# A change to a kernel

A Trainium2 kernel in raw Bass. Each change is traced through the code before it is run; then its result is given, and at the end why.

## The inputs

From the reference program:

~~~python
kernel_name = 'mk_sandwich_d1_jaxref_r8_2a0493'
~~~

The reference program's inputs, by name, type and shape:

~~~text
L0_attn_x: float32 [4, 512, 256]
L0_attn_Wq: float32 [2048, 256]
L0_attn_Wkv: float32 [256, 256]
L0_attn_Wkvh: float32 [32, 256]
L0_attn_Wg: float32 [32, 256]
L0_attn_Wout: float32 [256, 2048]
L0_ffn_router: float32 [256, 8]
L0_ffn_w_up_gate: float32 [8, 256, 352]
L0_ffn_w_down: float32 [8, 176, 256]
L0_ffn_shared_w_up_gate: float32 [256, 1408]
L0_ffn_shared_w_down: float32 [704, 256]
~~~

## The kernel

This version passes the check below. Parts that the changes do not touch are left out, as marked.

~~~python
from contextlib import ExitStack
import numpy as np
import concourse.bass as bass
from concourse import mybir
F32 = mybir.dt.float32
F32R = mybir.dt.float32r
BF16 = mybir.dt.bfloat16
U32 = mybir.dt.uint32
ALU = mybir.AluOpType
ACT = mybir.ActivationFunctionType
AX = mybir.AxisListType
P = 128
EPS = 1e-5
NT = 4
ROW_AT = [0, 128, 384, 768]
COL_AT = [0, 512, 896, 1152]
PACKED = 1280
S_BANKS = [[3], [2, 0], [1]]
PT_BANKS = [[0], [1, 3], [2]]
def s_slot(nt):
    return {3: (0, 0), 2: (1, 0), 0: (1, 384), 1: (2, 0)}[nt]
def pt_slot(mt):
    return {0: (0, 0), 1: (1, 0), 3: (1, 384), 2: (0, 0)}[mt]
def decoder_layer(nc, x, wq, w0, wout, cos_t, sin_t, ident, causal, before, iota8,
                  router, w_up, w_dn, sw_up, sw_dn, out, dims):
    B, SEQ, H, D, E, NE, NS, CAP, HID, SHID = dims
# ... lines 27 to 30 left out
    UNITS = H * B
    H2 = HID - P
    UPW = 3 * P - (P - 64 - H2)
    SCALE = float(1.0 / np.sqrt(D))
# ... lines 35 to 62 left out
    with ExitStack() as ctx:
        def sem(name):
            return ctx.enter_context(nc.semaphore(name))
        ps = [ctx.enter_context(nc.psum_tensor(f"ps{i}", [P, 512], F32)) for i in range(8)]
        ps_qo = ps[0]
        ps_s = [ps[1], ps[2], ps[3]]
        ps_pt = [ps[4], ps[5]]
        ps_acc = [ps[6], ps[7]]
        slab0 = -(-nc.sbuf_base // 32) * 32
        KB = 1024
        SLAB = 207 * KB
        ctx.enter_context(nc.sbuf_tensor("slab", [P, SLAB // 4], F32))
        def place(name, at, shape, dt=F32):
            return nc.alloc_sbuf_tensor_at(name, [P] + list(shape), dt, offset=slab0 + at)
        X_AT, XT_HI, XT_LO, Y_AT = 0, 16 * KB, 32 * KB, 48 * KB
        R1 = 64 * KB
        R2 = R1 + 40 * KB
        PT_AT = R2 + 72 * KB
# ... lines 81 to 94 left out
        q_sw = place("q_sw", Y_AT, [SEQ])
        q_cos = place("q_cos", Y_AT + 2 * KB, [SEQ])
        kh_row = place("kh_row", Y_AT + 4 * KB, [2, SEQ])
        q_hi = place("q_hi", Y_AT + 8 * KB, [2, SEQ], F32R)
        k_hi = place("k_hi", Y_AT + 12 * KB, [2, SEQ], F32R)
        PLAIN = 2
        q_rot = place("q_rot", Y_AT + 8 * KB, [PLAIN, SEQ])
        kh = place("kh", Y_AT + 12 * KB, [PLAIN, SEQ])
# ... lines 103 to 111 left out
        k_lo = place("k_lo", R2 + 44 * KB, [2, SEQ], F32R)
# ... lines 113 to 117 left out
        pt = place("pt", PT_AT, [2, PACKED])
        rope_sb = place("rope_sb", ROPE, [2 * SEQ])
        cos_sb, sin_sb = rope_sb[:, 0:SEQ], rope_sb[:, SEQ:2 * SEQ]
# ... lines 121 to 126 left out
        k_sw = place("k_sw", R2 + 42 * KB, [SEQ])
# ... lines 128 to 153 left out
        def split_view(n, at=0):
# ... lines 155 to 158 left out
        at = R2
# ... lines 160 to 169 left out
        at = R2 + 32 * KB
# ... lines 171 to 189 left out
        vcol = small("vcol", [TPB, B * H])
# ... lines 191 to 207 left out
        id_in, rope_in, consts_in, w0_in = sem("id_in"), sem("rope_in"), sem("consts_in"), sem("w0_in")
# ... lines 209 to 213 left out
        dve_c = sem("dve_c")
        w0_hi_ready, w0_split, rt_hi_ready, consts_made = (
            sem("w0_hi_ready"), sem("w0_split"), sem("rt_hi_ready"), sem("consts_made"))
# ... lines 217 to 236 stand in the diff
        var2_ready, rstd2_ready, std2_ready, shift_ready = (
            sem("var2_ready"), sem("rstd2_ready"), sem("std2_ready"), sem("shift_ready"))
        xn2_ready, out_normed = sem("xn2_ready"), sem("out_normed")
# ... lines 240 to 264 left out
        def head(i):
            return i % H
        def batch(i):
            return i // H
# ... lines 269 to 283 left out
        def xg_src(bank):
            return ps[2][:, 0:EO * P].rearrange("p (o n) -> p o n", o=EO) if bank == 2 else ps[bank][:]
# ... lines 286 to 289 left out
        GATE_BANK, KEY_BANK, VALUE_BANK = [2, 4, 5, 6], [1, 5, 6, 7], [7, 6, 7, 6]
# ... lines 291 to 308 left out
        def scatters_of(b, i):
            at = [route_step(b) + n for n in SCATTER_AT]
            return [m for m in range(2 * TPB) if at[m] == i or (i == UNITS and at[m] >= UNITS)]
        LOGIT_BANK = [None, None, 4, 6]
        TOKEN_AT = [(3, SPARE_AT), (3, SPARE_AT), (6, 0), (7, 0)]
# ... lines 314 to 335 left out
        def _(sp):
# ... lines 337 to 351 left out
                                     wout[d * WCH:(d + 1) * WCH].rearrange("h d e -> d h e")).then_inc(wo_in[d], 16)
            sp.wait_ge(hc_ready, 1)
# ... lines 354 to 361 stand in the diff
            def spread_inverse(i):
                sp.wait_ge(inv_ready, i + 1)
# ... lines 364 to 372 left out
            def load_shared(part):
                for n, a, at, p_, a2, at2, w in RUNS:
                    if p_ == part:
                        wide, wide2 = min(P, SHID - a * P), SHW[part][a2]
                        src = sw_up[n][:, :, 2 * P * a:2 * P * a + 2 * wide].rearrange("p o (k w) -> p o k w", k=2)
                        dst = sw_raw[part][:, :, 2 * P * a2:2 * P * a2 + 2 * wide2].rearrange("p o (k w) -> p o k w", k=2)
                        for o in range(EO):
                            sp.dma_start(dst[:, o, :, at2:at2 + w], src[:, o, :, at:at + w]).then_inc(sw_in, 16)
# ... lines 381 to 385 left out
            for i in range(UNITS):
# ... lines 387 to 392 left out
                if i + 5 < UNITS:
# ... lines 394 to 400 left out
                if i + 2 < UNITS:
                    spread_inverse(i + 2)
            sp.wait_ge(proj_psum, UNITS)
# ... lines 404 to 449 left out
        def _(act):
            act.dma_start(x_sb[:, 2:TPB, :], x_v[0, :, 2:TPB, :]).then_inc(x_in_rest, 16)
# ... lines 452 to 458 stand in the diff
            def normalize_x(b):
                act.wait_ge(xshift_ready, b)
                if b >= 2:
                    act.wait_ge(xt_psum, (b - 1) * EO)
                for t in range(TPB):
                    g = b * TPB + t
                    act.activation(xn[:, b % 2, t, :], x_sb[:, g, :], ACT.Identity, scale=rstd[:, g:g + 1],
                                   bias=shift[:, g:g + 1]).then_inc(xn_ready, 1)
            def head_of(b):
                for o in range(EO):
                    act.wait_ge(xt_psum, b * EO + o + 1)
                    act.copy(xt_hi[:, o, tok(b)], ps[TURN_BANKS[b][o]][:]).then_inc(xt_hi_ready, 1)
            def gates_of(b):
                act.wait_ge(gate_psum, b + 1)
                rows, src = slice(2 * H * b, 2 * H * (b + 1)), ps[GATE_BANK[b]]
                if b:
                    act.copy(kvh_t[rows, :], src[0:2 * H, :])
                    act.copy(f_t[rows, :], src[2 * H:4 * H, :]).then_inc(gate_copied, 1)
                else:
                    act.activation(f_t[rows, :], src[2 * H:4 * H, :], ACT.Sigmoid).then_inc(gate_copied, 1)
            def sigmoids():
# ... lines 480 to 491 stand in the diff
            def head_of_wq(h0, h1):
                act.wait_ge(wq_in[h0 // WCH], 16)
                act.copy(wq_hi[:, h0:h1, :, :].rearrange("p h o d -> p (h o d)"),
                         wq_raw[:, h0:h1, :].rearrange("p h n -> p (h n)")).then_inc(wq_hi_ready, 1)
# ... lines 496 to 507 stand in the diff
                    act.wait_ge(max_ready, 3 * i + (k + 1))
                    if i >= 2:
                        act.wait_ge(pt_psum, 3 * (i - 1))
                    for nt in tiles:
                        bank, at = s_slot(nt)
                        w = P * (nt + 1)
                        ins = act.activation(prob[:, i % 2, ROW_AT[nt]:ROW_AT[nt] + w], ps_s[bank][:, at:at + w], ACT.Exp,
                                             scale=-1.0, bias=neg_max[:, i % 2, nt:nt + 1], accum_out=row_sum[:, i % 2, nt:nt + 1])
                    ins.then_inc(exp_ready, 1)
            def first_turned(i):
                act.wait_ge(pt_psum, 3 * i + 1)
                if i >= 2:
                    act.wait_ge(o_psum, i - 1)
# ... lines 521 to 526 stand in the diff
                    act.wait_ge(s_psum, 3 * (i - 1))
                act.copy(k_hi[:, i % 2, :], kh_row[:, i % 2, :]).then_inc(kh_hi_ready, 1)
            def head_of_queries(i):
                act.wait_ge(q_sum_ready, i + 1 - PLAIN)
                if i >= 2:
                    act.wait_ge(s_psum, 3 * (i - 1))
                act.copy(q_hi[:, i % 2, :], q_sw[:]).then_inc(q_hi_ready, 1)
            def head_of_output(i):
# ... lines 535 to 537 left out
                act.copy(o_hi[:, i % 2, :], o_t[:]).then_inc(o_hi_ready, 1)
            def x_normed(b, tiles=range(TPB)):
                act.wait_ge(shift_ready, b + 1)
                if b == 0:
                    act.wait_ge(kh_scaled, 2 * H - PLAIN)
                elif b == 1:
                    act.wait_ge(rows_known, 1)
                    act.wait_ge(o_psum, 2 * H)
                else:
                    act.wait_ge(q_psum, UNITS)
                for t in tiles:
                    g = b * TPB + t
                    act.activation(xn2_tile(g), x_sb[:, g, :], ACT.Identity, scale=rstd[:, g:g + 1],
                                   bias=shift[:, g:g + 1]).then_inc(xn2_ready, 1)
            def head_of_quarter(b, n):
# ... lines 553 to 555 left out
                act.copy(xt_hi[:, o, at:at + 2 * P], ps_s[SPARE][:, SPARE_AT:SPARE_AT + 2 * P]).then_inc(xt_hi_ready, 1)
            def half_of_logits(b, half):
                act.wait_ge(logit_psum, 2 * b + half + 1)
                act.wait_ge(o_psum, H * (b + 2))
                act.copy(logit_rows[b][0:32, half * 2 * P:(half + 1) * 2 * P], ps_s[SPARE][0:32, SPARE_AT:SPARE_AT + 2 * P]) \
                    .then_inc(logit_copied, 1)
            def turned_head(b):
                for o in range(EO):
                    act.wait_ge(xt_psum, halves(b, o + 1))
                    act.copy(xt_hi[:, o, tok(b)], ps[turn_bank(b, o)][:]).then_inc(xt_hi_ready, 1)
# ... lines 566 to 570 left out
            def logits_copied(g):
                act.wait_ge(logit_psum, logit_parts(g))
                act.copy(logit_rows[g][0:32, :], ps[LOGIT_BANK[g]][0:32, :]).then_inc(logit_copied, 1)
            def factors_as_columns(k):
                act.wait_ge(vcol_psum, k + 1)
                if k:
                    src = ps[5][:].rearrange("p (m b c) -> p m b c", m=TPB, b=B)[:, :, 1:, H:]
                    act.copy(vcol[:, :, H:].rearrange("p m (b h) -> p m b h", b=B - 1), src).then_inc(vcol_ready, 1)
                else:
                    src = ps[6][:, 0:TPB * 2 * H].rearrange("p (m c) -> p m c", m=TPB)[:, :, H:]
                    act.copy(vcol[:, :, 0:H], src).then_inc(vcol_ready, 1)
# ... lines 582 to 584 left out
            act.copy(w0_hi[:], w0_raw[:]).then_inc(w0_hi_ready, 1)
            head_of_wq(0, WCH)
            head_of(0)
# ... lines 588 to 610 stand in the diff
            head_of(3)
            for h in range(WO_FIRST):
# ... lines 613 to 626 stand in the diff
                if i + 3 < UNITS:
                    head_of_keys(i + 3)
                if wq_head(i) is not None:
                    head_of_wq(wq_head(i), wq_head(i) + 1)
                if i == UNITS - 1:
# ... lines 632 to 635 left out
                if i + 2 < UNITS:
                    exps(i + 2, [0])
                if i + 3 < UNITS:
# ... lines 639 to 641 left out
                if i + 2 < UNITS:
                    exps(i + 2, [1, 2])
                if i == UNITS - 2:
                    x_normed(ROUTED)
                head_of_output(i)
                for b, n in routes(i):
                    if 0 <= n < 4:
                        head_of_quarter(b, n)
                    elif 4 <= n < 6:
                        half_of_logits(b, n - 4)
            def first_sum(j):
                for half in range(2):
                    act.wait_ge(sy_psum, 2 * j + half + 1)
                    t = j * TPB + 2 * half
                    act.copy(y_sb[:, t:t + 2, :].rearrange("p t e -> p (t e)"), ps[6 + half][:]).then_inc(sy_taken, 1)
# ... lines 657 to 670 left out
            def expert_head(e):
                for k, (bank, dst) in enumerate(XG_BANKS):
                    act.wait_ge(xg_psum, 3 * e + (k + 1))
                    act.copy(xg_dst(xg_hi, dst), xg_src(bank)).then_inc(xg_hi_ready, 1)
            def expert_steps(e0, last):
                for r in range(2):
# ... lines 677 to 687 left out
                    for k, (t0, n) in enumerate(YO_BANKS):
                        act.wait_ge(yo_psum, 3 * e + (k + 1))
                        act.copy(yo[:, t0:t0 + n, :], ps[6 + k % 2][:, 0:n * E]).then_inc(yo_ready, 1)
            def down_head(e, r):
                act.wait_ge(dn_in[r], 8 * (e - r) + 16)
                act.copy(dn_hi, dn_sb[:, r, 0, :])
                act.copy(dn2_both[0:LO, :], dn_sb[0:LO, r, 1, :])
                act.copy(dn2_both[LO:LO + H2, :], dn_sb[0:H2, r, 1, :]).then_inc(dn_hi_ready, 1)
# ... lines 696 to 701 left out
            for n, (t0, t1) in enumerate(LAST_LN):
# ... lines 703 to 707 left out
                for t in range(t0, t1):
                    act.activation(y_sb[:, t, :], y_sb[:, t, :], ACT.Identity, scale=rstd[:, t:t + 1],
                                   bias=out_shift[:, t:t + 1]).then_inc(out_normed, 1)
        @block.tensor
        def _(pe):
            pe.wait_ge(id_in, 16)
            def turn_x(b):
# ... lines 715 to 718 left out
                if b == 3:
                    pe.wait_ge(k_cos_ready, 3)
# ... lines 721 to 729 left out
            def gates(b):
                pe.wait_ge(w0_split, 1)
                pe.wait_ge(xt_lo_ready, (b + 1) * EO)
                if b == 2:
                    pe.wait_ge(k_cos_ready, 2)
                project_rows(ps[GATE_BANK[b]][:], slice(2 * P, 3 * P), b).then_inc(gate_psum, 1)
            def keys(b):
# ... lines 737 to 739 left out
                project_rows(ps[KEY_BANK[b]][:], slice(0, P), b).then_inc(k_psum, 1)
# ... lines 741 to 748 left out
            def turn_factors(k):
                pe.wait_ge(hc_ready, k + 1)
                bank, n = (5, 2 * H * B) if k else (6, 2 * H)
                if not k:
                    pe.wait_ge(v_ready, 2)
                for mt in range(TPB):
                    ins = pe.transpose(ps[bank][:, mt * n:(mt + 1) * n], hc_t[0:n, mt * P:(mt + 1) * P], id_f[0:n, 0:n])
# ... lines 756 to 762 stand in the diff
                if i < H:
                    pe.wait_ge(wq_ready, wq_part(i) + 1)
                h, b = head(i), batch(i)
                three_pass(pe, ps_qo[:], lambda o: wq_hi[:, h, o, :], lambda o: wq_lo[:, h, o, :],
# ... lines 767 to 773 stand in the diff
                    if i:
                        pe.wait_ge(exp_ready, 3 * (i - 1) + (k + 1))
                    for nt in tiles:
                        bank, at = s_slot(nt)
                        w = P * (nt + 1)
                        qs = slice(nt * P, (nt + 1) * P)
                        passes = ((q_rot, kh),) if i < PLAIN else ((q_hi, k_hi), (q_hi, k_lo), (q_lo, k_hi))
                        for j, (q_, k_) in enumerate(passes):
                            ins = pe.matmul(ps_s[bank][:, at:at + w], q_[:, r, qs], k_[:, r, 0:w],
                                            start=(nt == tiles[0] and j == 0),
                                            stop=(nt == tiles[-1] and j == len(passes) - 1))
                    ins.then_inc(s_psum, 1)
            def turn_probs(i, groups):
# ... lines 787 to 795 stand in the diff
                        pe.wait_ge(pt_first_ready, i + 1)
                    for mt in PT_BANKS[k]:
                        bank, at = pt_slot(mt)
                        for nt in range(mt, NT):
                            src = ROW_AT[nt] + mt * P
                            dst = at + (nt - mt) * P
                            ins = pe.transpose(ps_pt[bank][:, dst:dst + P], prob[:, i % 2, src:src + P], id_f[:])
# ... lines 803 to 815 stand in the diff
                                        start=(mt == 0), stop=(mt == PT_BANKS[-1][-1]))
                ins.then_inc(o_psum, 1)
            def gather_output(i):
                h, b, r = head(i), batch(i), i % 2
# ... lines 820 to 832 left out
            def turn(b):
                pe.wait_ge(xn2_ready, (b + 1) * TPB)
                if b == ROUTED:
                    pe.wait_ge(exp_ready, 3 * UNITS)
# ... lines 837 to 853 left out
            def spare_free(i):
                for b, n in routes(i):
                    if 0 < n <= 4:
                        pe.wait_ge(xt_lo_ready, quarters(b, n))
                    elif 4 < n <= 6:
                        pe.wait_ge(logit_copied, 2 * b + n - 4)
                    elif n == TURN_LOGITS + 1:
                        pe.wait_ge(token_taken, b + 1)
                    elif n == POSITIONS + 1:
                        pe.wait_ge(pos_taken, b + 1)
            def route_piece(i):
                spare_free(i)
                for b, n in routes(i):
                    if 0 <= n < 10 and i + 2 < UNITS:
# ... lines 868 to 870 left out
                    elif 4 <= n < 6:
                        half_of_logits(b, n - 4)
                    elif n == TURN_LOGITS:
                        turn_logits(b)
                    elif n == POSITIONS:
# ... lines 876 to 880 left out
            def turn_logits(g):
                pe.wait_ge(logit_copied, logit_parts(g))
                bank, at = TOKEN_AT[g]
                for t in range(TPB):
                    ins = pe.transpose(ps[bank][:, at + t * 32:at + (t + 1) * 32], logit_rows[g][0:32, t * P:(t + 1) * P],
# ... lines 886 to 902 left out
            pe.wait_ge(k_cos_ready, 1)
# ... lines 904 to 920 left out
            for i in range(UNITS):
                if i:
                    turn_probs(i, [0, 1])
                if i + 2 < UNITS:
# ... lines 925 to 927 left out
                if i + 2 < UNITS:
                    scores(i + 2, [2])
                if i == UNITS - 1:
# ... lines 931 to 934 left out
                if i == 1:
                    pe.wait_ge(v_ready, B)
                    pe.wait_ge(k_cos_ready, B)
                if i:
                    gather_output(i - 1)
                if i + 4 < UNITS:
                    queries(i + 4)
            gather_output(UNITS - 1)
# ... lines 943 to 1050 left out
        def _(dve):
# ... lines 1052 to 1063 left out
            def stats_of_x(b):
# ... lines 1065 to 1073 left out
                if b:
                    done(ins)
                    dve.tensor_scalar(neg_mean[:, ts], mv[:, ts, 0], -1.0, None, ALU.mult)
# ... lines 1077 to 1079 left out
            def normalize_first():
                dve.wait_ge(std_ready, 1)
                done(dve.reciprocal(rstd[:, 0:TPB], std[:, 0:TPB]))
                for t in range(TPB):
                    dve.tensor_scalar(xn[:, 0, t, :], x_sb[:, t, :], mv[:, t, 0:1], rstd[:, t:t + 1],
                                      ALU.subtract, ALU.mult).then_inc(xn_ready, 1)
            def rest_of(b):
                for o in range(EO):
# ... lines 1088 to 1097 stand in the diff
                n = 2 * H * B if k else 2 * H
                dve.wait_ge(f_ready, 1) if k else dve.wait_ge(gate_copied, 1)
                dve.memset(fcum_t[0:n, 0:1], 1.0)
                done(dve.tensor_tensor_scan(fcum_t[0:n, 1:SEQ], f_t[0:n, 0:SEQ - 1], ones_t[0:n, 0:SEQ - 1], 1.0,
                                            ALU.mult, ALU.mult))
            def scaled_gates(k):
                n = 2 * H * B if k else 2 * H
                done(dve.tensor_tensor(kvh_t[0:n, :], kvh_t[0:n, :] if k else ps[GATE_BANK[0]][0:n, :], fcum_t[0:n, :], ALU.mult))
            def sums_of_gates(k):
                n = 2 * H * B if k else 2 * H
                if k:
# ... lines 1109 to 1116 stand in the diff
                    dve.wait_ge(s_psum, 3 * i + (k + 1))
                    for nt in S_BANKS[k]:
                        bank, at = s_slot(nt)
                        s_ = ps_s[bank][:, at:at + P * (nt + 1)]
                        ins = dve.tensor_tensor_reduce(s_, s_, causal_row[:, (NT - 1 - nt) * P:], 1.0, BIG, ALU.add, ALU.min,
# ... lines 1122 to 1142 stand in the diff
                if i:
                    dve.wait_ge(o_lo_ready, i)
                dve.tensor_tensor(o_t[:], ps_qo[:], inv_row[:, i % 2, :], ALU.mult).then_inc(o_ready, 1)
# ... lines 1146 to 1152 left out
            def rest_of_wo(h):
                dve.wait_ge(wo_hi_ready, h + 1)
                dve.tensor_tensor(wo_lo[:, h, :], wo_raw[:, h, :], wo_hi[:, h, :].bitcast(F32), ALU.subtract) \
# ... lines 1156 to 1160 left out
            def tile_stats(t0, t1, src):
                for t in range(t0, t1):
                    ins = dve.bn_stats(stats[:, t, :], src(t))
# ... lines 1164 to 1175 left out
            def normalize_y(b, t):
                dve.wait_ge(rstd2_ready, 2 * b + 1)
                g = b * TPB + t
                dve.tensor_scalar(y_tile(b, t), y_tile(b, t), mv[:, g, 0:1], rstd[:, g:g + 1],
                                  ALU.subtract, ALU.mult).then_inc(y_n_ready, 1)
# ... lines 1181 to 1183 left out
            def shift_of(ts, shift):
                dve.scalar_tensor_tensor(shift[:, ts], mv[:, ts, 0], -1.0, rstd[:, ts], ALU.mult, ALU.mult) \
# ... lines 1186 to 1189 left out
            def rest_of_turned(b):
                for o in range(EO):
                    dve.wait_ge(xt_hi_ready, halves(b, o + 1))
                    dve.tensor_tensor(xt_lo[:, o, tok(b)], ps[turn_bank(b, o)][:], xt_hi[:, o, tok(b)].bitcast(F32),
                                      ALU.subtract).then_inc(xt_lo_ready, 1)
            def split_shared(n):
# ... lines 1196 to 1199 left out
                dve.tensor_tensor(sw_lo, sw_raw[n], sw_hi.bitcast(F32), ALU.subtract).then_inc(sw_split, 1)
            def first_scaled_keys(i):
                dve.wait_ge(kh_row_in[i], 16)
                dve.wait_ge(kt_ready, 1)
                dve.tensor_tensor(kh[:, i, :], kt[:, tok(0)], kh_row[:, i, :], ALU.mult).then_inc(kh_ready, 1)
            def rest_of_quarter(b, n):
# ... lines 1206 to 1208 left out
                dve.tensor_tensor(xt_lo[:, o, at:at + 2 * P], ps_s[SPARE][:, SPARE_AT:SPARE_AT + 2 * P],
                                  xt_hi[:, o, at:at + 2 * P].bitcast(F32), ALU.subtract).then_inc(xt_lo_ready, 1)
            def best_experts(g):
                logit, top, top_at = tables[g][0:3]
                dve.wait_ge(token_psum, g + 1)
                bank, at = TOKEN_AT[g]
                turned = ps[bank][:, at:at + TPB * 32].rearrange("p (t c) -> p t c", t=TPB)
# ... lines 1216 to 1223 left out
            def choose(g):
                logit, top, top_at, top_f, oh = tables[g][0:5]
                ins = dve.tensor_tensor(gap[:, group_tiles(g)], top[:, :, 1], top[:, :, 0], ALU.subtract)
# ... lines 1227 to 1234 left out
                ins = dve.tensor_tensor_scan(counts[g][:].rearrange("p e t -> p (e t)"),
                                             same_expert[:].rearrange("p e t -> p (e t)"),
                                             chosen[g][:].rearrange("p e t -> p (e t)"), 0.0, ALU.mult, ALU.add)
# ... lines 1238 to 1242 left out
            def find_slots(g):
# ... lines 1244 to 1249 left out
                for k in range(2):
                    ins = dve.tensor_tensor(pos_oh[:, k, :, :], oh[:, k, :, :], pos_sb[:], ALU.mult)
# ... lines 1252 to 1254 left out
                dve.scalar_tensor_tensor(slot[:], expert_of, float(CAP), pos[:, :, ts], ALU.mult, ALU.add)
                done(dve.tensor_scalar(keep[:, :, ts], pos[:, :, ts], float(CAP), None, ALU.is_lt))
                done(dve.scalar_tensor_tensor(slot_in[:], keep[:, :, ts], -SKIP, slot[:], ALU.mult, ALU.add))
                dve.tensor_scalar(at_in[:, :, ts], slot_in[:], SKIP, None, ALU.add).then_inc(slots_ready, 1)
                done(dve.tensor_scalar(pos[:, :, ts], pos[:, :, ts], float(CAP - 1), None, ALU.min))
                dve.scalar_tensor_tensor(at_out[:, :, ts], expert_of, float(CAP), pos[:, :, ts], ALU.mult, ALU.add) \
                    .then_inc(rows_known, 1)
            stats_of_x(0)
            normalize_first()
# ... lines 1264 to 1288 stand in the diff
            for h in range(WO_FIRST):
                rest_of_wo(h)
            for i in range(UNITS):
# ... lines 1292 to 1297 left out
                if i + 1 < UNITS:
# ... lines 1299 to 1313 left out
                for b, n in routes(i):
                    if 1 <= n < 5:
                        rest_of_quarter(b, n - 1)
                    elif n == TURN_LOGITS + 1:
                        if b:
                            dve.wait_ge(kh_scaled, 3 * H - PLAIN)
                        best_experts(b)
                    elif n == TURN_LOGITS + 2:
                        choose(b)
                    elif n == POSITIONS + 1:
                        find_slots(b)
# ... lines 1325 to 1346 stand in the diff
                for i in tiles:
                    w, n = SHW[j // B][i], SHG[j // B][i]
# ... lines 1349 to 1351 left out
                    dve.tensor_tensor(s_hid[0:w, j % 2, i, :], s_sg[0:w, i, :], ups, ALU.mult).then_inc(s_hid_ready, 1)
# ... lines 1353 to 1389 left out
            done(dve.tensor_tensor(cw[:, 1, :], cw[:, 0, :], egap[:], ALU.mult))
            done(dve.tensor_tensor(cw[:], cw[:], keep[:], ALU.mult))
            def expert_rest(e):
                for k, (bank, o) in enumerate(XG_BANKS):
                    dve.wait_ge(xg_hi_ready, 3 * e + (k + 1))
                    dve.tensor_tensor(xg_dst(xg_lo, o), xg_src(bank), xg_dst(xg_hi, o).bitcast(F32),
                                      ALU.subtract).then_inc(xg_ready, 1)
            def expert_steps(e0, last):
                for r in range(2):
                    e = e0 + r
                    for c in range(2):
# ... lines 1401 to 1404 left out
                        dve.tensor_tensor(hid[:, c, :], sg[:, c, :], ps[4][:, 0:HC], ALU.mult).then_inc(gu_free, 1)
# ... lines 1406 to 1408 left out
                        dve.tensor_tensor(hid_lo[:, cs], hid[:, c, :], hid_hi[:, cs].bitcast(F32),
                                          ALU.subtract).then_inc(hid_ready, 1)
                        dve.wait_ge(silu_ready, 2 * m + 2)
                        dve.tensor_tensor(hid2[0:H2, c, :], sg2[0:H2, c, :], ps[5][64:64 + H2, 0:HC],
                                          ALU.mult).then_inc(gu_free, 1)
# ... lines 1414 to 1416 left out
                        dve.tensor_tensor(hid2_both[LO:LO + H2, cs], hid2[0:H2, c, :],
                                          hid2_both[0:H2, cs].bitcast(F32), ALU.subtract).then_inc(hid_ready, 1)
# ... lines 1419 to 1429 left out
            def routed_sum(pair):
                for k in range(2):
                    for t in range(2 * pair, 2 * pair + 2):
# ... lines 1433 to 1436 left out
                        dve.scalar_tensor_tensor(y_sb[:, t, :], got[:, g % GR, :], cw[:, k, t:t + 1], y_sb[:, t, :],
                                                 ALU.mult, ALU.add).then_inc(got_used, 1)
# ... lines 1439 to 1472 left out
        def _(pool):
# ... lines 1474 to 1476 left out
            pool.tensor_tensor(w0_lo[:], w0_raw[:], w0_hi[:].bitcast(F32), ALU.subtract).then_inc(w0_split, 1)
            def rest_of_wq(h0, h1):
                pool.wait_ge(wq_hi_ready, wq_part(h0) + 1)
                hs = slice(h0, h1)
                pool.tensor_tensor(wq_lo[:, hs, :, :].rearrange("p h o d -> p (h o d)"),
                                   wq_raw[:, hs, :].rearrange("p h n -> p (h n)"),
                                   wq_hi[:, hs, :, :].bitcast(F32).rearrange("p h o d -> p (h o d)"),
                                   ALU.subtract).then_inc(wq_ready, 1)
            def inverse_std(b):
# ... lines 1486 to 1489 left out
                pool.tensor_tensor(shift[:, ts], neg_mean[:, ts], rstd[:, ts], ALU.mult).then_inc(xshift_ready, 1)
            def constants():
# ... lines 1492 to 1494 left out
                pool.wait_ge(rt_hi_ready, 1)
                pool.tensor_tensor(rt_lo[:], rt_raw[:], rt_hi[:].bitcast(F32), ALU.subtract)
# ... lines 1497 to 1510 stand in the diff
                if i < PLAIN:
                    pool.tensor_tensor(q_rot[:, i, :], q_cos[:], q_sw[:], ALU.add).then_inc(q_ready, 1)
                else:
                    pool.tensor_tensor(q_sw[:], q_cos[:], q_sw[:], ALU.add).then_inc(q_sum_ready, 1)
            def rest_of_queries(i):
# ... lines 1516 to 1521 stand in the diff
                    .then_inc(kh_scaled, 1)
            def rest_of_output(i):
                pool.wait_ge(o_hi_ready, i + 1)
                pool.tensor_tensor(o_lo[:, i % 2, :], o_t[:], o_hi[:, i % 2, :].bitcast(F32), ALU.subtract) \
# ... lines 1526 to 1544 left out
                    if m == 0 and b == 0:
                        pool.wait_ge(slots_cleared, 8 * 16)
                    scatter(b, m)
# ... lines 1548 to 1565 stand in the diff
            for i in range(UNITS):
                if i:
# ... lines 1568 to 1575 stand in the diff
                for b in range(B - 1):
                    n = i - back_step(b)
                    if n == 2 or n == 9:
                        inverse_std2(b, n // 9)
                    if n == 5 or n == 7:
                        add_y(b, n // 7)
                for b in range(ROUTED):
                    scatters(b, i)
                if i + 3 < UNITS:
# ... lines 1585 to 1587 left out
            rest_of_output(UNITS - 1)
            for b in range(ROUTED):
                scatters(b, UNITS)
# ... lines 1591 to 1597 left out
            def split_up(e, r, first):
# ... lines 1599 to 1604 left out
                pool.tensor_tensor(lo, up_raw[:, r, :, :], hi.bitcast(F32), ALU.subtract).then_inc(up_ready, 1)
            def rest_of_down(e, r):
                pool.wait_ge(dn_hi_ready, e + 1)
                pool.tensor_tensor(dn_lo, dn_sb[:, r, 0, :], dn_hi.bitcast(F32), ALU.subtract)
                pool.tensor_tensor(dn2_lo[0:H2, :], dn_sb[0:H2, r, 1, :], dn2_both[0:H2, :].bitcast(F32),
                                   ALU.subtract).then_inc(dn_ready, 1)
# ... lines 1611 to 1631 left out
def kernel(**inputs):
# ... lines 1633 to 1639 left out
    B, SEQ, E = x.shape
    D = wkv.shape[0] // 2
    H = wq.shape[0] // D
# ... lines 1643 to 1670 left out
    arrays = {
# ... lines 1672 to 1676 left out
        "sin_t": _np.concatenate([-sin, sin]).astype(f32),
# ... lines 1678 to 1694 left out
~~~

## The check

Each version is built for the chip and then run in the instruction-level simulator with its race detector on. The run must end, and the outputs must be finite and agree with the reference within bounds. A version can fail by a data race, a semaphore race, a deadlock, NaN or inf, wrong values, a read of memory that it has not written, or a refusal by the build. The simulator fills memory that was never written with NaN and refuses most reads of bytes that still belong to an earlier tile. The race detector takes semaphore waits and drains, with what follows from them, as order. Queue order serves between TensorE's matmuls and transposes, except in the row-tile case below; on another engine it does not order a compute instruction's write after an earlier compute instruction's read, whatever the distance. It also counts as data races, when nothing orders them, two engines on one PSUM bank and 32-partition quadrant, reads included; two matmuls from different row tiles of one tiling mode into one bank and quadrant; and two Pool instructions in which different Q7 cores both read or both write the same 16 partitions, the cores being counted from each operand's start partition. A wait on an engine's compute instruction covers its earlier compute instructions. Most reads of SBUF or PSUM bytes last written under another tensor's name are refused, padding included.

## Change 1, to the kernel above

~~~diff
--- before.py
+++ after.py
@@ -217,20 +217,22 @@
         var_ready, std_ready, xn_ready = sem("var_ready"), sem("std_ready"), sem("xn_ready")
         rstd_ready, xshift_ready = sem("rstd_ready"), sem("xshift_ready")
         xt_psum, xt_hi_ready, xt_lo_ready = sem("xt_psum"), sem("xt_hi_ready"), sem("xt_lo_ready")
-        k_psum, k_swapped, k_cos_ready, k_sin_ready, kt_ready = (
-            sem("k_psum"), sem("k_swapped"), sem("k_cos_ready"), sem("k_sin_ready"), sem("kt_ready"))
+        k_psum, k_cos_ready, k_sin_ready, kt_ready = (
+            sem("k_psum"), sem("k_cos_ready"), sem("k_sin_ready"), sem("kt_ready"))
         gate_psum, gate_copied, v_psum = sem("gate_psum"), sem("gate_copied"), sem("v_psum")
         v_ready = sem("v_ready")
         f_ready, hc_ready, vcol_psum, vcol_ready = sem("f_ready"), sem("hc_ready"), sem("vcol_psum"), sem("vcol_ready")
         wq_hi_ready, wq_ready, wo_hi_ready, wo_ready = (
             sem("wq_hi_ready"), sem("wq_ready"), sem("wo_hi_ready"), sem("wo_ready"))
-        q_psum, q_swapped, q_cos_ready, q_sin_ready, q_sum_ready, q_hi_ready, q_ready = (
-            sem("q_psum"), sem("q_swapped"), sem("q_cos_ready"), sem("q_sin_ready"), sem("q_sum_ready"),
+        q_psum, q_cos_ready, q_sin_ready, q_sum_ready, q_hi_ready, q_ready = (
+            sem("q_psum"), sem("q_cos_ready"), sem("q_sin_ready"), sem("q_sum_ready"),
             sem("q_hi_ready"), sem("q_ready"))
-        kh_scaled, kh_hi_ready, kh_ready = sem("kh_scaled"), sem("kh_hi_ready"), sem("kh_ready")
+        kh_scaled, kh_hi_ready, kh_ready, k_lo_ready = (
+            sem("kh_scaled"), sem("kh_hi_ready"), sem("kh_ready"), sem("k_lo_ready"))
         s_psum, max_ready, exp_ready, inv_ready = sem("s_psum"), sem("max_ready"), sem("exp_ready"), sem("inv_ready")
         inv_stored, inv_row_in = ([sem(f"{n}{r}") for r in range(2)] for n in ("inv_stored", "inv_row_in"))
-        pt_psum, pt_first_ready, pt_rest_ready = sem("pt_psum"), sem("pt_first_ready"), sem("pt_rest_ready")
+        pt_psum, pt_first_ready, pt_second_ready, pt_rest_ready = (
+            sem("pt_psum"), sem("pt_first_ready"), sem("pt_second_ready"), sem("pt_rest_ready"))
         o_psum, o_ready, o_hi_ready, o_lo_ready = sem("o_psum"), sem("o_ready"), sem("o_hi_ready"), sem("o_lo_ready")
         proj_psum, y_taken = sem("proj_psum"), sem("y_taken")
         y_n_ready, x2_ready = sem("y_n_ready"), sem("x2_ready")
@@ -354,8 +356,10 @@
             sp.dma_start(kvh_dram[0:2 * H, :], hc_t[0:2 * H, :]).then_inc(kvh_stored, 16)
             sp.wait_ge(kvh_stored, 16)
             def load_kh_row(i):
-                if i >= 2:
+                if 2 <= i < 2 + PLAIN:
                     sp.wait_ge(kh_ready, i - 1)
+                elif i >= 2 + PLAIN:
+                    sp.wait_ge(k_lo_ready, i - 1 - PLAIN)
                 row = batch(i) * 2 * H + head(i)
                 sp.dma_start(kh_row[:, i % 2, :], kvh_dram[row:row + 1, :].to_broadcast([P, SEQ])) \
                     .then_inc(kh_row_in[i % 2], 16)
@@ -452,7 +456,8 @@
             act.dma_start(wq_raw[:, 0:WCH, :].rearrange("p h (o d) -> p h o d", o=EO),
                           wq[0:WCH].rearrange("h p o d -> p h o d")).then_inc(wq_in[0], 16)
             act.dma_start(cos_sb, cos_t).then_inc(rope_in, 16)
-            act.dma_start(sin_sb, sin_t).then_inc(rope_in, 16)
+            act.dma_start(sin_sb[0:64, :], sin_t[64:P, :]).then_inc(rope_in, 16)
+            act.dma_start(sin_sb[64:P, :], sin_t[0:64, :]).then_inc(rope_in, 16)
             def std_of_first():
                 act.wait_ge(var_ready, 1)
                 act.activation(std[:, 0:TPB], mv[:, 0:TPB, 1], ACT.Sqrt, bias=eps_sb[:, 0:1]).then_inc(std_ready, 1)
@@ -480,12 +485,6 @@
                 act.wait_ge(gate_copied, B)
                 act.wait_ge(hc_ready, 1)
                 act.activation(f_t, f_t, ACT.Sigmoid).then_inc(f_ready, 1)
-            def swapped_keys(b):
-                act.wait_ge(k_psum, b + 1)
-                if b:
-                    act.wait_ge(kt_ready, b)
-                act.mul(k_sw[0:64, :], ps[KEY_BANK[b]][64:128, :], -SCALE)
-                act.mul(k_sw[64:128, :], ps[KEY_BANK[b]][0:64, :], -SCALE).then_inc(k_swapped, 1)
             def values_of(b):
                 act.wait_ge(v_psum, b + 1)
                 act.copy(vp[:, b * TPB:(b + 1) * TPB, :], ps[VALUE_BANK[b]][:]).then_inc(v_ready, 1)
@@ -496,12 +495,6 @@
             def head_of_wo(h):
                 act.wait_ge(wo_in[h // WCH], 16)
                 act.copy(wo_hi[:, h, :], wo_raw[:, h, :]).then_inc(wo_hi_ready, 1)
-            def swap_q(i):
-                act.wait_ge(q_psum, i + 1)
-                if i:
-                    act.wait_ge(q_ready, i)
-                act.copy(q_sw[0:64, :], ps_qo[64:128, :])
-                act.copy(q_sw[64:128, :], ps_qo[0:64, :]).then_inc(q_swapped, 1)
             def exps(i, groups=range(3)):
                 for k in groups:
                     tiles = S_BANKS[k]
@@ -521,6 +514,15 @@
                 col = batch(i) * H + head(i)
                 act.activation(pt[:, i % 2, COL_AT[0]:COL_AT[0] + SEQ], ps_pt[0][:], ACT.Copy,
                                scale=vcol[:, 0, col:col + 1]).then_inc(pt_first_ready, 1)
+            def second_turned(i):
+                col = batch(i) * H + head(i)
+                act.wait_ge(pt_psum, 3 * i + 2)
+                for mt in PT_BANKS[1]:
+                    bank, at = pt_slot(mt)
+                    w = SEQ - mt * P
+                    ins = act.activation(pt[:, i % 2, COL_AT[mt]:COL_AT[mt] + w], ps_pt[bank][:, at:at + w], ACT.Copy,
+                                         scale=vcol[:, mt, col:col + 1])
+                ins.then_inc(pt_second_ready, 1)
             def head_of_keys(i):
                 act.wait_ge(kh_scaled, i + 1 - PLAIN)
                 if i >= 2:
@@ -588,23 +590,17 @@
             gates_of(0)
             act.activation(neg_max[:, 0, 1:2], eps_sb[:, 0:1], ACT.Exp)
             normalize_x(1)
-            swapped_keys(0)
             head_of(1)
             values_of(0)
-            swap_q(0)
             gates_of(1)
             normalize_x(2)
-            swapped_keys(1)
             values_of(1)
-            swap_q(1)
             factors_as_columns(0)
             head_of(2)
             head_of_wq(WCH, 2 * WCH)
             exps(0)
-            swap_q(2)
             normalize_x(3)
             gates_of(2)
-            swapped_keys(2)
             head_of_keys(2)
             head_of_queries(2)
             values_of(2)
@@ -613,14 +609,12 @@
                 head_of_wo(h)
             exps(1)
             for i in range(UNITS):
-                if i + 3 < UNITS:
-                    swap_q(i + 3)
                 first_turned(i)
+                second_turned(i)
                 if i and wo_head(i - 1) is not None:
                     head_of_wo(wo_head(i - 1))
                 if i == 0:
                     gates_of(B - 1)
-                    swapped_keys(B - 1)
                     values_of(B - 1)
                 if i == 2:
                     sigmoids()
@@ -756,7 +750,7 @@
                 ins.then_inc(vcol_psum, 1)
             def queries(i):
                 if i:
-                    pe.wait_ge(q_swapped, i)
+                    pe.wait_ge(q_sin_ready, i)
                     pe.wait_ge(q_cos_ready, i)
                 if i >= 4:
                     pe.wait_ge(o_ready, i - 3)
@@ -767,7 +761,7 @@
                            lambda o: xt_hi[:, o, tok(b)], lambda o: xt_lo[:, o, tok(b)]).then_inc(q_psum, 1)
             def scores(i, groups=range(3)):
                 pe.wait_ge(q_ready, i + 1)
-                pe.wait_ge(kh_ready, i + 1)
+                pe.wait_ge(kh_ready, i + 1) if i < PLAIN else pe.wait_ge(k_lo_ready, i + 1 - PLAIN)
                 r = i % 2
                 for k in groups:
                     tiles = S_BANKS[k]
@@ -787,9 +781,9 @@
                 pe.wait_ge(exp_ready, 3 * i + 3)
                 for k in groups:
                     if k == 0 and i:
-                        pe.wait_ge(pt_rest_ready, 2 * i)
+                        pe.wait_ge(pt_rest_ready, i)
                     if k == 1 and i:
-                        pe.wait_ge(pt_rest_ready, 2 * i - 1)
+                        pe.wait_ge(pt_second_ready, i)
                     if k == 1 and i == FACTOR_STEP + 1:
                         pe.wait_ge(vcol_ready, 2)
                     if k == 2:
@@ -803,13 +797,13 @@
                     ins.then_inc(pt_psum, 1)
             def weigh_values(i):
                 n = min(i + 4, UNITS)
-                pe.wait_ge(q_swapped, n)
+                pe.wait_ge(q_sin_ready, n)
                 pe.wait_ge(q_cos_ready, n)
                 if i:
                     pe.wait_ge(o_ready, i)
                 b = batch(i)
                 for k, tiles in enumerate(PT_BANKS):
-                    pe.wait_ge(pt_rest_ready, 2 * i + k) if k else pe.wait_ge(pt_first_ready, i + 1)
+                    pe.wait_ge((pt_first_ready, pt_second_ready, pt_rest_ready)[k], i + 1)
                     for mt in tiles:
                         cols = slice(COL_AT[mt], COL_AT[mt] + SEQ - mt * P)
                         ins = pe.matmul(ps_qo[:, mt * P:SEQ], vp[:, b * TPB + mt, :], pt[:, i % 2, cols],
@@ -1088,10 +1082,14 @@
                     dve.wait_ge(xt_hi_ready, b * EO + o + 1)
                     dve.tensor_tensor(xt_lo[:, o, tok(b)], ps[TURN_BANKS[b][o]][:],
                                       xt_hi[:, o, tok(b)].bitcast(F32), ALU.subtract).then_inc(xt_lo_ready, 1)
-            def cos_of_keys(b):
+            def rope_products_of_keys(b):
                 if b:
                     dve.wait_ge(kt_ready, b)
-                dve.wait_ge(k_swapped, b + 1)
+                dve.wait_ge(k_psum, b + 1)
+                src = ps[KEY_BANK[b]]
+                dve.scalar_tensor_tensor(k_sw[0:64, :], src[64:P, :], -SCALE, sin_sb[64:P, :], ALU.mult, ALU.mult)
+                dve.scalar_tensor_tensor(k_sw[64:P, :], src[0:64, :], -SCALE, sin_sb[0:64, :], ALU.mult, ALU.mult) \
+                    .then_inc(k_sin_ready, 1)
                 dve.scalar_tensor_tensor(k_cos[:], ps[KEY_BANK[b]][:], -SCALE, cos_sb, ALU.mult, ALU.mult) \
                     .then_inc(k_cos_ready, 1)
             def products_of_gates(k):
@@ -1109,8 +1107,12 @@
                     dve.wait_ge(vcol_ready, 1)
                     dve.wait_ge(kvh_stored, 16)
                 dve.tensor_tensor_scan(hc_t[0:n, :], ones_t[0:n, :], kvh_t[0:n, :], 0.0, ALU.mult, ALU.add).then_inc(hc_ready, 1)
-            def cos_q(i):
-                dve.wait_ge(q_swapped, i + 1)
+            def rope_products(i):
+                dve.wait_ge(q_psum, i + 1)
+                if i:
+                    dve.wait_ge(q_ready, i)
+                dve.tensor_tensor(q_sw[0:64, :], ps_qo[64:P, :], sin_sb[64:P, :], ALU.mult)
+                dve.tensor_tensor(q_sw[64:P, :], ps_qo[0:64, :], sin_sb[0:64, :], ALU.mult).then_inc(q_sin_ready, 1)
                 dve.tensor_tensor(q_cos[:], ps_qo[:], cos_sb, ALU.mult).then_inc(q_cos_ready, 1)
             def maxima(i, groups=range(3)):
                 for k in groups:
@@ -1122,21 +1124,14 @@
                                                        neg_max[:, i % 2, nt:nt + 1])
                     ins.then_inc(max_ready, 1)
             def rest_turned(i):
-                col = batch(i) * H + head(i)
+                mt, col = PT_BANKS[2][0], batch(i) * H + head(i)
                 if i >= 2:
                     dve.wait_ge(o_psum, i - 1)
-                for k in (1, 2):
-                    dve.wait_ge(pt_psum, 3 * i + (k + 1))
-                    for mt in PT_BANKS[k]:
-                        bank, at = pt_slot(mt)
-                        w = SEQ - mt * P
-                        ins = dve.tensor_scalar(pt[:, i % 2, COL_AT[mt]:COL_AT[mt] + w], ps_pt[bank][:, at:at + w],
-                                                vcol[:, mt, col:col + 1], None, ALU.mult)
-                    ins.then_inc(pt_rest_ready, 1)
-            def rest_of_keys(i):
-                dve.wait_ge(kh_hi_ready, i + 1 - PLAIN)
-                dve.tensor_tensor(k_lo[:, i % 2, :], kh_row[:, i % 2, :], k_hi[:, i % 2, :].bitcast(F32), ALU.subtract) \
-                    .then_inc(kh_ready, 1)
+                dve.wait_ge(pt_psum, 3 * i + 3)
+                bank, at = pt_slot(mt)
+                w = SEQ - mt * P
+                dve.tensor_scalar(pt[:, i % 2, COL_AT[mt]:COL_AT[mt] + w], ps_pt[bank][:, at:at + w],
+                                  vcol[:, mt, col:col + 1], None, ALU.mult).then_inc(pt_rest_ready, 1)
             def divide_output(i):
                 dve.wait_ge(o_psum, i + 1)
                 dve.wait_ge(inv_row_in[i % 2], 16 * (i // 2 + 1))
@@ -1264,25 +1259,24 @@
             rest_of(0)
             stats_of_x(1)
             products_of_gates(0)
-            dve.wait_ge(rope_in, 32)
+            dve.wait_ge(rope_in, 48)
             scaled_gates(0)
             sums_of_gates(0)
-            cos_of_keys(0)
+            rope_products_of_keys(0)
             rest_of(1)
-            cos_q(0)
+            rope_products(0)
             stats_of_x(2)
             first_scaled_keys(0)
-            cos_of_keys(1)
+            rope_products_of_keys(1)
             stats_of_x(3)
             dve.wait_ge(consts_made, 1)
             maxima(0)
-            cos_q(1)
+            rope_products(1)
             first_scaled_keys(1)
             rest_of(2)
-            cos_q(2)
-            cos_of_keys(2)
+            rope_products(2)
+            rope_products_of_keys(2)
             inverses(0)
-            rest_of_keys(2)
             maxima(1)
             rest_of(3)
             dve.wait_ge(vcol_ready, 1)
@@ -1325,22 +1319,22 @@
                 if i > 1 and wo_head(i - 2) is not None:
                     rest_of_wo(wo_head(i - 2))
                 if i + 3 < UNITS:
-                    cos_q(i + 3)
+                    rope_products(i + 3)
+                if i == 0:
+                    rope_products_of_keys(B - 1)
+                if i + 2 < UNITS:
+                    maxima(i + 2, [0])
                 rest_turned(i)
-                if i == 0:
-                    cos_of_keys(B - 1)
                 if i + 2 < UNITS:
-                    maxima(i + 2)
+                    maxima(i + 2, [1, 2])
                 if i == UNITS - 1:
                     rest_of_turned(ROUTED)
                 divide_output(i)
                 if i == 0:
                     dve.wait_ge(kt_ready, B)
-                if i + 3 < UNITS:
-                    rest_of_keys(i + 3)
                 if i == UNITS - 3:
                     dve.wait_ge(q_psum, UNITS)
-                    dve.wait_ge(kh_ready, UNITS)
+                    dve.wait_ge(k_lo_ready, UNITS - PLAIN)
                     dve.wait_ge(scattered[0], 2 * TPB * 16)
                     split_shared(0)
             def shared_hidden(j, tiles=range(SH)):
@@ -1497,14 +1491,9 @@
                 pool.memset(causal_row[:, 0:SEQ - P], 0.0)
                 pool.tensor_scalar(causal_row[:, SEQ - P:], causal_f[:], -1.0, None, ALU.mult).then_inc(consts_made, 1)
             def roped_keys(b):
-                pool.wait_ge(k_swapped, b + 1)
-                pool.tensor_tensor(k_sw[:], k_sw[:], sin_sb, ALU.mult).then_inc(k_sin_ready, 1)
                 pool.wait_ge(k_sin_ready, b + 1)
                 pool.wait_ge(k_cos_ready, b + 1)
                 pool.tensor_tensor(kt[:, tok(b)], k_cos[:], k_sw[:], ALU.add).then_inc(kt_ready, 1)
-            def sin_q(i):
-                pool.wait_ge(q_swapped, i + 1)
-                pool.tensor_tensor(q_sw[:], q_sw[:], sin_sb, ALU.mult).then_inc(q_sin_ready, 1)
             def rotate(i):
                 pool.wait_ge(q_cos_ready, i + 1)
                 pool.wait_ge(q_sin_ready, i + 1)
@@ -1516,6 +1505,10 @@
                 pool.wait_ge(q_hi_ready, i + 1 - PLAIN)
                 pool.tensor_tensor(q_lo[:, i % 2, :], q_sw[:], q_hi[:, i % 2, :].bitcast(F32), ALU.subtract) \
                     .then_inc(q_ready, 1)
+            def rest_of_keys(i):
+                pool.wait_ge(kh_hi_ready, i + 1 - PLAIN)
+                pool.tensor_tensor(k_lo[:, i % 2, :], kh_row[:, i % 2, :], k_hi[:, i % 2, :].bitcast(F32), ALU.subtract) \
+                    .then_inc(k_lo_ready, 1)
             def scale_keys(i):
                 pool.wait_ge(kh_row_in[i % 2], 16 * (i // 2 + 1))
                 pool.tensor_tensor(kh_row[:, i % 2, :], kt[:, tok(batch(i))], kh_row[:, i % 2, :], ALU.mult) \
@@ -1548,18 +1541,15 @@
             inverse_std(1)
             rest_of_wq(0, WCH)
             constants()
-            pool.wait_ge(rope_in, 32)
             roped_keys(0)
-            sin_q(0)
             rotate(0)
             inverse_std(2)
             roped_keys(1)
             inverse_std(3)
-            sin_q(1)
             rotate(1)
             scale_keys(2)
-            sin_q(2)
             rotate(2)
+            rest_of_keys(2)
             rest_of_wq(WCH, 2 * WCH)
             roped_keys(2)
             rest_of_queries(2)
@@ -1568,8 +1558,8 @@
                     rest_of_output(i - 1)
                 if i + 3 < UNITS:
                     scale_keys(i + 3)
-                    sin_q(i + 3)
                     rotate(i + 3)
+                    rest_of_keys(i + 3)
                 if i == 0:
                     roped_keys(B - 1)
                     pool.wait_ge(kt_ready, B)
~~~

### Trace

1. Hunks in order.
- Semaphores: `k_swapped` and `q_swapped` go; `k_lo_ready` and `pt_second_ready` come.
- SP: `load_kh_row` waits `kh_ready` for i=2,3 and `k_lo_ready` from 4.
- ACT: `sin_t` loads as two swapped halves; `swapped_keys` and `swap_q` go; `second_turned` is added (ps[5] to `pt` columns of mt 1 and 3).
- PE: waits are renamed in `queries`, `scores`, `turn_probs`, `weigh_values`.
- DVE: `rope_products` and `rope_products_of_keys` write `q_sw` and `k_sw`; `rest_turned` keeps only group 2; maxima are split; the `rope_in` wait is 48.
- Pool: `sin_q` and the sine multiply go; `rest_of_keys` arrives.

2. Is the sine sign right? `sin_t` is `[-sin, sin]`, so `sin_sb[0:64]` holds +sin and `sin_sb[64:P]` holds -sin. `q_sw[0:64] = ps_qo[64:P] * sin_sb[64:P]` gives -sin times the upper half. `q_sw[64:P]` gives +sin times the lower half. These are the old products. Keys do the same with `-SCALE`, applied once to each product.

3. Operands: each product has one PSUM input and one SBUF input, both starting at partition 64 or both at 0. The rule of one PSUM tensor input holds, and there are not two SBUF tensor inputs in different quadrants. The output is fp32 in SBUF.

4. Rope load: three DMAs give 16+16+16=48. DVE waits for 48, the full count, before its first rope product. Pool no longer reads `sin_sb`, so its dropped wait guards nothing printed.

5. `q_sw` reuse. `rope_products(i)` waits `q_ready` i. At i=1 that is `rotate(0)`. At i=3 it is `q_ready` 3, from `rest_of_queries(2)`, itself after `q_hi_ready` 1, so the ACT and Pool reads are over. At UNITS-1 the formula is unchanged. `rotate` waits both product semaphores. `queries(i)` waits `q_sin_ready` and `q_cos_ready` at i, both DVE, the only printed readers of projected queries in ps[0].

6. `k_sw` reuse. `if b: dve.wait_ge(kt_ready, b)` orders the DVE write after the Pool add. `k_cos_ready` is incremented by a DVE instruction behind both swapped reads, so a PE wait on it covers all key-bank reads.

7. Did the removed ACT reads carry other order? Formerly `k_cos_ready` 3 followed `swapped_keys(2)`, hence ACT's `gates_of(2)` read of bank 5 and the bank-6 reads of `values_of(1)` and `factors_as_columns(0)`. `q_swapped` 2 and 3 likewise covered `gates_of(1)` and `exps(0)`. Not all of these side effects remain: `k_cos_ready` 3 no longer covers ACT's `gates_of(2)` read. `turn_x(3)` waits `k_cos_ready` 3; its banks and other waits, the waits of `keys`, and the prologue order on PE are left out. `turn_probs(0)` writes ps[5] after `exp_ready` 3, which ACT passes before `gates_of(2)`. Some wait such as `v_ready` 3 for bank 7, shared by `values(2)` and `keys(3)`, would cover it, but it is not printed. This stays an open exposure, not a proven race.

8. `kh_row` and `k_lo`. `first_scaled_keys` brings `kh_ready` to 2. `load_kh_row(2)` and `(3)` wait 1 and 2. `load_kh_row(4)` waits `k_lo_ready` 1, which is unit 2, the previous user of row 0. `scores(2)` waits 1; `scores(UNITS-1)` waits UNITS-2, the total. `k_lo` is overwritten after `kh_hi_ready`, whose ACT copy waited `s_psum` 3*(i-1), so `scores(i-2)` has finished. DVE's later wait for UNITS-PLAIN matches that total. Each semaphore has one incrementing engine.

9. Can Pool's prologue stall? `rest_of_keys(2)` needs `head_of_keys(2)`, behind `exps(0)`, `normalize_x(3)` and `gates_of(2)`. `scale_keys(2)` and `inverse_std(3)` are already issued on Pool. DVE's `rest_of(2)` waits for ACT and PE work, not for Pool's `rest_of_keys(2)`. The second `rest_of_wq` now comes later. It was already behind `rotate(2)`, so queries 0 to 2 cannot need it. Whether `queries(3)` does depends on the unprinted WCH; ps[5] viewed as `(m b c)` gives 512/(4·4)=32 gate rows, so H=16, which is compatible with WCH=4.

10. Loop, middle trip i. Pool's `rest_of_keys(i+3)` needs ACT's `head_of_keys(i+3)`, which needs `kh_scaled` i+2 (Pool, just before) and `s_psum` 3(i+2), from `scores(i+1)` on PE's previous trip. ACT first passes `second_turned(i)`, needing `pt_psum` 3i+2. `scores(i+2)` uses `k_lo_ready` i+1, from Pool's previous trip. No cycle. At i=0, `roped_keys(3)` follows `rest_of_keys(3)`, and DVE asks for `kt_ready` B only after `divide_output(0)`. At UNITS-1 nothing new is issued on Pool.

11. Turned probabilities. Group 0 of unit i overwrites ps[4], last read by DVE's group 2; it waits `pt_rest_ready` i. Group 1 overwrites ps[5], read by ACT; it waits `pt_second_ready` i. `weigh_values` waits the three semaphores at i+1. `second_turned` writes `pt` behind `first_turned`'s wait on `o_psum` i-1, so unit i-2 is consumed. Its mt=1 region is columns 512 to 896 and mt=3 is 1152 to 1280, matching the packing.

12. Does ACT read its own `vcol` safely? Later ACT increments reach PE through `exp_ready`, and PE answers with `pt_psum`. The wait for 3i+2 therefore covers the early `vcol` write.

13. Factors at FACTOR_STEP. `turn_factors(1)` writes ps[5], now read by ACT, and `hc_ready` does not stand for those readers. A call after `weigh_values` is covered by `pt_second_ready` i+1. PE's group 1 at FACTOR_STEP+1 waits `vcol_ready` 2. If ACT's `factors_as_columns(1)` stood in trip FACTOR_STEP+1, `second_turned` ahead of it would deadlock; in trip FACTOR_STEP it is fine. Both call sites are left out.

14. Maxima: `maxima(i+2, [0])` before `rest_turned(i)` needs `scores(i+2)` group 0, which depends on `exp_ready` 3(i+1)+1. That also covers `exps(i)`'s read of the reused `neg_max` slot. Groups 1 and 2 follow, keeping `max_ready` in order.

15. Weighing. All printed counts and buffer reuses balance. The riskiest new access is `second_turned` reading ps[5] and writing `pt`; it is closed by `pe.wait_ge(pt_second_ready, i)` and by the earlier `o_psum` wait. The remaining risks are ACT coverage lost with `k_swapped` and `q_swapped`, a possible race first, and the unseen place of `factors_as_columns(1)`, a possible hang. The forecast is a pass.

Verdict before the run: it passes the check (chance of passing: 72 in 100).

### Result

The version failed with a data race.

~~~text
RaceCondition: Single-core race (core 0)
WRITE(k_lo_70) without proper synchronization with prior op WRITE(k_cos_87) which is DVE instruction #110, but this WRITE is only synchronized with DVE instructions through #107.
Prior Instruction I-8528 : DVE TensorScalarPtr out=[dt.float32@k_cos_87_set:[[512, 128], [1, 512]]] in=[dt.float32@ps7_set:[[512, 128], [1, 512]], -0.08838834764831843, dt.float32@rope_sb_77_set:[[1024, 128], [1, 512]]] op0=AluOpType.mult reverse0=False op1=AluOpType.mult reverse1=False apply_transpose=False is_tensor_scalar_addr=False is_scalar_tensor_tensor=True is_tensor_tensor_scan=False negate_second_output=False  update:S[k_cos_ready]++1
Current Instruction I-10970 :  PL TensorTensor wait:S[kh_hi_ready]>=2 out=[dt.float32r@k_lo_70_set+512:[[1024, 128], [1, 512]]] in=[dt.float32@kh_row_56_set+512:[[1024, 128], [1, 512]], dt.float32@k_hi_58_set+512:[[1024, 128], [1, 512]]] op=AluOpType.subtract  update:S[k_lo_ready]++1
~~~

## Trying a fix

Pool's write to `k_lo` at +512, row 1, is `rest_of_keys(3)`: it waits `kh_hi_ready` 2. The earlier write, DVE #110, reads ps7, which is `KEY_BANK[3]`: it is the `k_cos` product of `rope_products_of_keys(B - 1)`. The two names share bytes. Pool is ordered only through #107, likely the `q_cos` product that `rotate(3)` waited for; #108 and #109 fit the two `k_sw` products. Change 1 put `rest_of_keys(i + 3)` ahead of `roped_keys(B - 1)` in trip 0; the old DVE call followed `dve.wait_ge(kt_ready, B)`. The write must follow both the last `k_cos` product and Pool's read of it. Pool's existing `kt_ready` B wait supplies both, so the call belongs after it. `rest_of_keys(2)` writes row 0 and can stay.

~~~diff
--- before.py
+++ after.py
@@ -1560,8 +1560,9 @@
                     scale_keys(i + 3)
                     rotate(i + 3)
-                    rest_of_keys(i + 3)
                 if i == 0:
                     roped_keys(B - 1)
                     pool.wait_ge(kt_ready, B)
+                if i + 3 < UNITS:
+                    rest_of_keys(i + 3)
                 for b in range(B - 1):
                     n = i - back_step(b)
~~~

In trip 0 `roped_keys(3)` waits `k_cos_ready` 4, and `kt_ready` 4 completes Pool's read before `k_lo` row 1 is written. DVE's fourth key product precedes `maxima(2, [0])` and needs no `k_lo_ready` 2, so no printed cycle arises; `scores(3)` comes a trip later. Counts and later trips stay the same. The risks left are another hidden alias, ACT order lost with `k_swapped`, and the left-out place of `factors_as_columns(1)`. A pass is likelier than not. Chance of passing: 73 in 100.

The patched version passed the check.

The pass bears out the order: `rest_of_keys(3)` now stands behind `roped_keys(B - 1)` and Pool's `kt_ready` B wait. It also agrees with leaving `rest_of_keys(2)` in place. The place of `k_cos` is still read from the message, and the patched version was not run on a chip. The patch cures the fault with waits already there. In trip 0 it gives up issuing this `k_lo` write ahead of the last key sum; the work stays on Pool.

## Why change 1 failed

The deciding rule is that accesses to shared bytes from different engines, at least one of them a write, need a synchronised order, whatever names the tensors bear; the Trainium skill's architecture overview calls unsynchronised access to the same memory a real hazard. Before the change, DVE's one-time `kt_ready` B wait protected this write. On a chip (not run) either the keys of batch 3 or the `k_lo` of unit 3 could be corrupted.

The trace in hindsight. Step 8 checked `k_lo` only against its own earlier use, "so `scores(i-2)` has finished", and did not ask whether another name occupied row 1. Step 10 wrote down the faulty order, "`roped_keys(3)` follows `rest_of_keys(3)`", but tested it only for a cycle. It also noted that DVE asks for `kt_ready` B after `divide_output(0)`, without asking what that wait had protected.

Change 1's diff points to the answer: the wait stood immediately before the deleted DVE call `rest_of_keys(i + 3)`. Such a one-time wait for all roped keys suggests space that the key temporaries still hold. The printed placements support the question: `k_sw` takes 2 KB from `R2 + 42 * KB`, ending where `k_lo` begins.

Step 15's "All printed counts and buffer reuses balance" did not hold for this reuse, and it could not be settled while the place of `k_cos` was left out. Its choice of `second_turned` as the riskiest new access, its list of remaining risks and its forecast of a pass missed the moved `k_lo` write. The exposures left open in steps 7 and 13 were not what failed; the patched version keeps those lines and passed, which settles nothing about the chip.

To carry over. When an access moves to another engine, list the waits and the earlier instructions that stood before it on the old engine, one-time waits included. For each that protected bytes it touches, find an order on the new engine that does the same, above all where buffers are placed by hand and may overlap.
